# Finer-grained handoffs in the conditioning pipeline, biases loaded as rows and transposed on the PE, and reordered scale, hidden-layer, residual and store work

A Trainium2 kernel in raw Bass, reviewed for correctness before it was run.

## The reference

~~~python
import numpy as np
import jax
import jax.numpy as jnp
def _softmax(x, axis=-1):
    return jax.nn.softmax(x, axis=axis)
def _gelu(x):
    return jax.nn.gelu(x, approximate=True)
def _silu(x):
    return jax.nn.silu(x)
def _sigmoid(x):
    return jax.nn.sigmoid(x)
def _layernorm(x, axis=-1, eps=1e-05):
    m = jnp.mean(x, axis=axis, keepdims=True)
    v = jnp.var(x, axis=axis, keepdims=True)
    return (x - m) / jnp.sqrt(v + eps)
def _scatter_add(tgt, idx, src, axis=0):
    return tgt.at[idx].add(src)
def _segment_sum(src, seg, n):
    return jax.ops.segment_sum(src, seg, n)
kernel_name = 'mk_adaln_ffn_d1_seqx_r8_f71a4a'
def setup_inputs(seed: int=0):
    np.random.seed(seed)
    _w = jnp.asarray
    def _rec_inputs():
        import jax
        import jax.numpy as jnp
        _rk = jax.random.key(seed)
        x = -8.015e-05 + 0.9999 * jax.random.normal(jax.random.fold_in(_rk, 1), (128, 32, 256), jnp.float32)
        _lenS = 32 - jax.random.randint(jax.random.fold_in(_rk, 7), (128,), 0, max(1, 32 // 4) + 1, jnp.int32)
        _lenS2 = 32 - jax.random.randint(jax.random.fold_in(_rk, 8), (128,), 0, max(1, 32 // 4) + 1, jnp.int32)
        cond_1024 = 0.00191187 + 0.999416 * jax.random.normal(jax.random.fold_in(_rk, 11), (128, 128), jnp.float32)
        return (x, cond_1024)
    x, cond_1024 = _rec_inputs()
    def _L0_cond_setup():
        import jax, jax.numpy as jnp
        import numpy as np
        B, N, V_DIM, Q_DIM = (32, 100, 256, 128)
        key = jax.random.key(seed)
        k1, k2, k3, k4 = jax.random.split(key, 4)
        v = jax.random.normal(k1, (B, N, V_DIM), dtype=jnp.float32)
        q = jax.random.normal(k2, (B, Q_DIM), dtype=jnp.float32)
        W3 = jax.random.normal(k3, (Q_DIM, V_DIM), dtype=jnp.float32) * (1.0 / np.sqrt(Q_DIM))
        b3 = jnp.zeros((V_DIM,), dtype=jnp.float32)
        W2 = jax.random.normal(k4, (V_DIM, V_DIM), dtype=jnp.float32) * (1.0 / np.sqrt(V_DIM))
        b2 = jnp.zeros((V_DIM,), dtype=jnp.float32)
        return {'v': v, 'q': q, 'W3': W3, 'b3': b3, 'W2': W2, 'b2': b2}
    _L0_cond_all = _L0_cond_setup()
    _L0_cond_in = {k: v for k, v in _L0_cond_all.items() if k in ('W3', 'b3', 'W2', 'b2')}
    del _L0_cond_all
    def _L0_ffn_setup():
        import jax, jax.numpy as jnp
        import numpy as np
        D_MODEL = 256
        HIDDEN = int(2 * D_MODEL * 4 / 3)
        def ternary_quant(w):
            s = jnp.mean(jnp.abs(w))
            q = jnp.clip(jnp.round(w / s), -1.0, 1.0) * s
            return w + jax.lax.stop_gradient(q - w)
        key = jax.random.key(seed)
        k0, k1, k2, k3 = jax.random.split(key, 4)
        x = jax.random.normal(k0, (4, 512, D_MODEL), dtype=jnp.float32)
        std_in = 1.0 / np.sqrt(D_MODEL)
        std_h = 1.0 / np.sqrt(HIDDEN)
        w1 = jax.random.uniform(k1, (HIDDEN, D_MODEL), jnp.float32, -std_in, std_in)
        w3 = jax.random.uniform(k2, (HIDDEN, D_MODEL), jnp.float32, -std_in, std_in)
        w2 = jax.random.uniform(k3, (D_MODEL, HIDDEN), jnp.float32, -std_h, std_h)
        return {'x': x, 'w1': w1, 'w3': w3, 'w2': w2}
    _L0_ffn_all = _L0_ffn_setup()
    _L0_ffn_in = {k: v for k, v in _L0_ffn_all.items() if k in ('w1', 'w3', 'w2')}
    del _L0_ffn_all
    return {'x': x, 'cond_1024': cond_1024, 'L0_cond_W3': _L0_cond_in['W3'], 'L0_cond_b3': _L0_cond_in['b3'], 'L0_cond_W2': _L0_cond_in['W2'], 'L0_cond_b2': _L0_cond_in['b2'], 'L0_ffn_w1': _L0_ffn_in['w1'], 'L0_ffn_w3': _L0_ffn_in['w3'], 'L0_ffn_w2': _L0_ffn_in['w2']}
def reference(x, cond_1024, L0_cond_W3, L0_cond_b3, L0_cond_W2, L0_cond_b2, L0_ffn_w1, L0_ffn_w3, L0_ffn_w2):
    import jax
    import jax.numpy as jnp
    def _L0_cond_ref(v, q, W3, b3, W2, b2):
        import jax, jax.numpy as jnp
        import numpy as np
        B, N, V_DIM, Q_DIM = (32, 100, 256, 128)
        q_emb = jax.nn.relu(q @ W3 + b3)
        n = v.shape[1]
        v_sum = jnp.sum(v, axis=1, keepdims=True)
        x = (n * v + v_sum) * q_emb[:, None, :]
        return jax.nn.relu(x @ W2 + b2)
    def _L0_ffn_ref(x, w1, w3, w2):
        import jax, jax.numpy as jnp
        import numpy as np
        D_MODEL = 256
        HIDDEN = int(2 * D_MODEL * 4 / 3)
        def ternary_quant(w):
            s = jnp.mean(jnp.abs(w))
            q = jnp.clip(jnp.round(w / s), -1.0, 1.0) * s
            return w + jax.lax.stop_gradient(q - w)
        w1q = ternary_quant(w1)
        w3q = ternary_quant(w3)
        w2q = ternary_quant(w2)
        h1 = jnp.einsum('bsd,hd->bsh', x, w1q)
        h3 = jnp.einsum('bsd,hd->bsh', x, w3q)
        g = jax.nn.silu(h1) * h3
        return jnp.einsum('bsh,dh->bsd', g, w2q)
    x = x + _L0_ffn_ref(_L0_cond_ref(x, cond_1024, L0_cond_W3, L0_cond_b3, L0_cond_W2, L0_cond_b2), L0_ffn_w1, L0_ffn_w3, L0_ffn_w2)
    return x
_drawn_inputs = setup_inputs
def setup_inputs(seed=0):
    import zlib
    import numpy as np
    out = dict(_drawn_inputs(seed))
    spreads = {'L0_cond_b3': (0.0, 0.1), 'L0_cond_b2': (0.0, 0.8)}
    factors = {}
    for name, (base, spread) in spreads.items():
        noise = np.random.default_rng([zlib.crc32(name.encode()), seed]).standard_normal(out[name].shape)
        drawn = base * np.exp(spread * noise) if base else spread * noise
        out[name] = jnp.asarray(drawn.astype(out[name].dtype))
    for name, factor in factors.items():
        out[name] = (out[name] * factor).astype(out[name].dtype)
    return out
~~~

## The kernel before

This version passed the check below.

~~~python
from contextlib import ExitStack
import concourse.bass as bass
from concourse import mybir
F32 = mybir.dt.float32
F32R = mybir.dt.float32r
BF16 = mybir.dt.bfloat16
ALU = mybir.AluOpType
ACT = mybir.ActivationFunctionType
AX = mybir.AxisListType
P = 128
BANK = 512
def adaln_ternary_ffn_kernel(nc, x, cond, W3, b3, W2, b2, w1, w3, w2, out):
    B, S, D = x.shape
    Q = cond.shape[1]
    H = w1.shape[0]
    DC = D // P
    HC = H // P
    HR = H - HC * P
    HR2 = 64
    RM = HR2 + HR
    STEPS = HC + 1
    GT = BANK
    NG = B * S // GT
    GB = GT // S
    TT = GT // P
    W_COUNT = float(H * D)
    assert B == P and Q == P and HR <= 32 + 10 and 2 * HR <= P and NG == 8 and GT % S == 0
    x_v = x.rearrange("b s d -> (b s) d").rearrange("(g t p) d -> g p t d", t=TT, p=P)
    out_v = out.rearrange("b s d -> (b s) d").rearrange("(g t p) d -> g p t d", t=TT, p=P)
    with ExitStack() as ctx:
        def sb(name, shape, dt):
            return ctx.enter_context(nc.sbuf_tensor(name, shape, dt))
        def sem(name):
            return ctx.enter_context(nc.semaphore(name))
        cond_sb = sb("cond_sb", [P, Q], F32)
        condT = sb("condT", [P, B], F32)
        W3_sb = sb("W3_sb", [P, D], F32)
        W2_sb = sb("W2_sb", [P, DC, D], F32)
        b3_sb = sb("b3_sb", [P, DC], F32)
        b2_sb = sb("b2_sb", [P, DC], F32)
        qT = sb("qT", [P, NG, DC, GB], F32)
        w1_sb = sb("w1_sb", [P, STEPS, D], F32)
        w3_sb = sb("w3_sb", [P, STEPS, D], F32)
        w2_sb = sb("w2_sb", [P, DC, H], F32)
        w1_t = sb("w1_t", [P, STEPS, D], BF16)
        w3_t = sb("w3_t", [P, STEPS, D], BF16)
        w2_t = sb("w2_t", [P, DC, H], BF16)
        below = sb("below", [P, STEPS * D], BF16)
        abs_sums = sb("abs_sums", [P, 6], F32)
        scales = sb("scales", [P, 3], F32)
        limits = sb("limits", [P, 3], F32)
        neg_limits = sb("neg_limits", [P, 3], F32)
        inverse = sb("inverse", [P, 3], F32)
        checked = sb("checked", [P, 3], F32)
        out_scale = sb("out_scale", [P, 1], F32)
        T13 = sb("T13", [P, DC, 2 * HC * P + P], F32R)
        T2 = sb("T2", [P, STEPS, D], F32R)
        ident = sb("ident", [P, P], F32)
        ident16 = sb("ident16", [P, P], BF16)
        ones = sb("ones", [P, P], F32)
        xs = [sb(f"xs{u}", [P, TT, D], F32) for u in range(2)]
        vsum = [sb(f"vsum{u}", [P, DC, GB], F32) for u in range(2)]
        y = [sb(f"y{u}", [P, DC, GT], F32) for u in range(2)]
        x1 = [sb(f"x1{u}", [P, DC, GT], F32) for u in range(2)]
        ct = [sb(f"ct{u}", [P, DC, GT], F32) for u in range(2)]
        c_hi = sb("c_hi", [P, NG, DC, GT], F32R)
        c_lo = sb("c_lo", [P, NG, DC, GT], F32R)
        silu = [y[u][:, 0, :] for u in range(2)]
        gf = [y[0][:, 1, :], y[1][:, 1, :], x1[0][:, 0, :]]
        g_hi = [sb(f"g_hi{j}", [P, GT], F32R) for j in range(HC)]
        g_lo = [sb(f"g_lo{j}", [P, GT], F32R) for j in range(HC)]
        g_rest = sb("g_rest", [P, GT], F32R)
        xo = sb("xo", [P, NG, TT, D], F32)
        bank = ctx.enter_context(nc.psum_tensor("bank", [P, 8, BANK], F32))
        xT = [bank[:, 2 * u:2 * u + DC, :] for u in range(2)]
        z = [bank[:, 4 + c, :] for c in range(DC)]
        h1 = [bank[:, 2 * s, :] for s in range(3)]
        h3 = [bank[:, 2 * s + 1, :] for s in range(3)]
        o = [bank[:, 6 + b, :].rearrange("p (t d) -> p t d", t=2) for b in range(TT // 2)]
        condT_ps = bank[:, 4, 0:B]
        qT_ps = bank[:, 5, 0:DC * B].rearrange("p (c b) -> p c b", c=DC)
        sums_ps = bank[:, 6, 0:6]
        w_ps = [bank[:, 6 + b, :].bitcast(BF16) for b in range(2)]
        got_cond, got_W3, got_W2, got_b = sem("got_cond"), sem("got_W3"), sem("got_W2"), sem("got_b")
        got_w1, got_w3, got_w2 = sem("got_w1"), sem("got_w3"), sem("got_w2")
        got_xs = [sem(f"got_xs{u}") for u in range(2)]
        got_xo = sem("got_xo")
        stored = sem("stored")
        const_ready = sem("const_ready")
        zero_ready = sem("zero_ready")
        condT_done, condT_copied, q_done, q_ready = (sem("condT_done"), sem("condT_copied"), sem("q_done"),
                                                     sem("q_ready"))
        abs_done, sums_done, scale_step = sem("abs_done"), sem("sums_done"), sem("scale_step")
        below_done, ternary_done = sem("below_done"), sem("ternary_done")
        wT_done, wT_copied = sem("wT_done"), sem("wT_copied")
        xT_done = sem("xT_done")
        vsum_done = sem("vsum_done")
        y_done = sem("y_done")
        x1_done = sem("x1_done")
        z_done = sem("z_done")
        ct_done = sem("ct_done")
        c_hi_done = sem("c_hi_done")
        ct_free = sem("ct_free")
        h1_done, h3_done = sem("h1_done"), sem("h3_done")
        silu_done, g_done, g_hi_done, g_lo_done = sem("silu_done"), sem("g_done"), sem("g_hi_done"), sem("g_lo_done")
        o_done = [sem(f"o_done{b}") for b in range(2)]
        o_read = [sem(f"o_read{b}") for b in range(2)]
        block = ctx.enter_context(nc.Block())
        def group_batches(ap):
            return ap.rearrange("p c (b s) -> p (c b) s", s=S)
        def over_sequence(ap):
            return ap.unsqueeze(2).broadcast_to([P, DC * GB, S])
        def at(g):
            return g if isinstance(g, int) else bass.ds(g, 1)
        def group_of(tensor, g):
            return tensor[:, g] if isinstance(g, int) else \
                tensor[:, bass.ds(g, 1)].rearrange("p a c n -> p (a c) n")
        def rows_of(j):
            return slice(0, P) if j < HC else slice(0, HR)
        def later(g, j, by):
            return (g, j + by) if j + by < STEPS else (g + 1, j + by - STEPS)
        def h3_of(j):
            return h3[j % 3]
        @block.sync
        def _(sp):
            sp.sem_inc(ct_free, 2)
            sp.dma_start(cond_sb[:], cond).then_inc(got_cond, 16)
            sp.dma_start(W3_sb[:], W3).then_inc(got_W3, 16)
            sp.dma_start(xs[0][:], x_v[0]).then_inc(got_xs[0], 16)
            sp.dma_start(W2_sb[:], W2.rearrange("(c p) n -> p c n", p=P)).then_inc(got_W2, 16)
            sp.dma_start(xs[1][:], x_v[1]).then_inc(got_xs[1], 16)
            for w_sb, w, got in ((w1_sb, w1, got_w1), (w3_sb, w3, got_w3)):
                sp.dma_start(w_sb[:, 0:HC, :], w[0:HC * P, :].rearrange("(j p) d -> p j d", p=P)).then_inc(got, 16)
                sp.dma_start(w_sb[0:HR, HC, :], w[HC * P:H, :]).then_inc(got, 16)
            sp.dma_start(w2_sb[:], w2.rearrange("(c p) h -> p c h", p=P)).then_inc(got_w2, 16)
            with sp.Fori(0, NG // 2 - 1) as i:
                for u in range(2):
                    sp.wait_ge(xT_done, i * 2 + u + 1)
                    sp.dma_start(xs[u][:], x_v[bass.ds(i * 2 + u + 2, 1)].rearrange("a p t d -> p (a t) d")
                                 ).then_inc(got_xs[u], 16)
            for g in range(NG):
                sp.dma_start(xo[:, g], x_v[g]).then_inc(got_xo, 16)
            with sp.Fori(0, NG) as g:
                sp.wait_ge(o_read[0], g + 1)
                sp.wait_ge(o_read[1], g + 1)
                sp.dma_start(out_v[bass.ds(g, 1)].rearrange("a p t d -> p (a t) d"),
                             xo[:, bass.ds(g, 1)].rearrange("p a t d -> p (a t) d")).then_inc(stored, 16)
            sp.wait_ge(stored, 16 * NG)
        @block.gpsimd
        def _(pool):
            for c in range(DC):
                pool.dma_start(b3_sb[:, c:c + 1], b3[c * P:(c + 1) * P].rearrange("(p a) -> p a", a=1)).then_inc(got_b, 16)
                pool.dma_start(b2_sb[:, c:c + 1], b2[c * P:(c + 1) * P].rearrange("(p a) -> p a", a=1)).then_inc(got_b, 16)
            nc.gpsimd.memset(ident[:], 0.0).then_inc(const_ready, 1)
            pool.wait_ge(const_ready, 1)
            nc.gpsimd.affine_select(out=ident[:], in_=ident[:], compare_op=ALU.not_equal, fill=1.0, base=0,
                                    pattern=[[-1, P]], channel_multiplier=1).then_inc(const_ready, 1)
            pool.wait_ge(const_ready, 2)
            nc.gpsimd.tensor_copy(ident16[:], ident[:]).then_inc(const_ready, 1)
            nc.gpsimd.memset(ones[:], 1.0).then_inc(const_ready, 1)
            nc.gpsimd.memset(abs_sums[:], 0.0).then_inc(zero_ready, 1)
            nc.gpsimd.memset(T13[:, :, 2 * HC * P:].bitcast(F32), 0.0).then_inc(zero_ready, 1)
            nc.gpsimd.memset(T2[:, HC, :].bitcast(F32), 0.0).then_inc(zero_ready, 1)
            nc.gpsimd.memset(g_rest[:].bitcast(F32), 0.0).then_inc(zero_ready, 1)
            def scale_by_q(g, u):
                pool.wait_ge(y_done, g + 1)
                qg = group_of(qT, g)
                nc.gpsimd.tensor_tensor(group_batches(x1[u][:]), group_batches(y[u][:]),
                                        over_sequence(qg.rearrange("p c b -> p (c b)")), ALU.mult).then_inc(x1_done, 1)
            pool.wait_ge(q_ready, DC)
            with pool.Fori(0, NG // 2) as i:
                for u in range(2):
                    scale_by_q(i * 2 + u, u)
        @block.scalar
        def _(act):
            act.wait_ge(condT_done, 1)
            nc.scalar.copy(condT[:], condT_ps).then_inc(condT_copied, 1)
            act.wait_ge(got_b, 16 * 4)
            act.wait_ge(q_done, DC)
            for c in range(DC):
                nc.scalar.activation(qT[:, :, c, :], qT_ps[:, c, :].rearrange("p (g b) -> p g b", b=GB), ACT.Relu,
                                     bias=b3_sb[:, c:c + 1]).then_inc(q_ready, 1)
            act.wait_ge(zero_ready, 1)
            n = 0
            for k, (w_sb, got) in enumerate(((w1_sb, got_w1), (w3_sb, got_w3))):
                act.wait_ge(got, 32)
                for part, col in ((w_sb[:, 0:HC, :], 2 * k), (w_sb[0:HR, HC:STEPS, :], 2 * k + 1)):
                    rows = part.shape[0]
                    if n:
                        act.wait_ge(abs_done, n)
                    nc.scalar.activation(below[0:rows, 0:part.shape[1] * D].rearrange("p (j d) -> p j d", d=D), part,
                                         ACT.Abs, accum_out=abs_sums[0:rows, col:col + 1]).then_inc(abs_done, 1)
                    n += 1
            act.wait_ge(got_w2, 16)
            act.wait_ge(abs_done, n)
            nc.scalar.activation(below[:, 0:DC * H], w2_sb[:].rearrange("p c h -> p (c h)"), ACT.Abs,
                                 accum_out=abs_sums[:, 4:5]).then_inc(abs_done, 1)
            def relu_and_hi(g, u):
                act.wait_ge(ct_free, g + 1)
                for c in range(DC):
                    act.wait_ge(z_done, g * DC + c + 1)
                    nc.scalar.activation(ct[u][:, c, :], z[c], ACT.Relu, bias=b2_sb[:, c:c + 1]).then_inc(ct_done, 1)
                act.wait_ge(ct_done, g * DC + DC)
                nc.scalar.copy(group_of(c_hi, g), ct[u][:]).then_inc(c_hi_done, 1)
            with act.Fori(0, NG // 4) as i:
                for u in range(2):
                    relu_and_hi(i * 2 + u, u)
            for g in range(NG // 2, NG - 2):
                relu_and_hi(g, g % 2)
            act.wait_ge(zero_ready, 4)
            for k in range(2):
                act.wait_ge(wT_done, k + 1)
                for c in range(DC):
                    nc.scalar.copy(T13[:, c, k * HC * P:(k + 1) * HC * P], w_ps[c][:, 0:HC * P])
                    nc.scalar.copy(T13[:, c, 2 * HC * P + k * HR2:2 * HC * P + k * HR2 + HR],
                                   w_ps[c][:, HC * P:H]).then_inc(wT_copied, 1)
            for g in range(NG - 2, NG):
                relu_and_hi(g, g % 2)
            act.wait_ge(wT_done, 3)
            half = STEPS // 2
            nc.scalar.copy(T2[:, 0:half, :], w_ps[0][:, 0:half * D].rearrange("p (j d) -> p j d", d=D)
                           ).then_inc(wT_copied, 1)
            nc.scalar.copy(T2[:, half:HC, :], w_ps[1][:, 0:(HC - half) * D].rearrange("p (j d) -> p j d", d=D)
                           ).then_inc(wT_copied, 1)
            for row in (0, HR2):
                nc.scalar.copy(T2[row:row + HR, HC, :], w_ps[1][0:HR, (HC - half) * D:STEPS * D - half * D]
                               ).then_inc(wT_copied, 1)
            def silu_step(g, j):
                r = rows_of(j)
                act.wait_ge(h1_done, g * STEPS + j + 1)
                nc.scalar.activation(silu[j % 2][r], h1[j % 3][r], ACT.Silu, scale=checked[r, 0:1]
                                     ).then_inc(silu_done, 1)
            def hi_step(g, j):
                act.wait_ge(g_done, g * STEPS + j + 1)
                nc.scalar.copy(g_hi[j][:] if j < HC else g_rest[0:HR, :], gf[j % 3][rows_of(j)]).then_inc(g_hi_done, 1)
            act.wait_ge(scale_step, 5)
            silu_step(0, 0)
            with act.Fori(0, NG - 1) as g:
                for j in range(STEPS):
                    silu_step(*later(g, j, 1))
                    hi_step(g, j)
            for j in range(STEPS):
                if j + 1 < STEPS:
                    silu_step(NG - 1, j + 1)
                hi_step(NG - 1, j)
        @block.tensor
        def _(pe):
            pe.wait_ge(got_cond, 16)
            pe.wait_ge(const_ready, 4)
            pe.transpose(condT_ps, cond_sb[:], ident[:]).then_inc(condT_done, 1)
            pe.wait_ge(got_W3, 16)
            pe.wait_ge(condT_copied, 1)
            for c in range(DC):
                pe.matmul(qT_ps[:, c, :], W3_sb[:, c * P:(c + 1) * P], condT[:], start=True, stop=True
                          ).then_inc(q_done, 1)
            def transpose_x(u, load):
                pe.wait_ge(got_xs[u], load * 16 + 16)
                for c in range(DC):
                    for t in range(TT):
                        last = pe.transpose(xT[u][:, c, t * P:(t + 1) * P], xs[u][:, t, c * P:(c + 1) * P], ident[:])
                last.then_inc(xT_done, 1)
            def project_c(g, u):
                pe.wait_ge(x1_done, g + 1)
                pe.wait_ge(ct_done, g * DC)
                for c in range(DC):
                    for k in range(DC):
                        last = pe.matmul(z[c], W2_sb[:, k, c * P:(c + 1) * P], x1[u][:, k, :],
                                         start=(k == 0), stop=(k == DC - 1))
                    last.then_inc(z_done, 1)
            transpose_x(0, 0)
            transpose_x(1, 0)
            pe.wait_ge(abs_done, 5)
            pe.matmul(sums_ps[:, 0:5], ones[:], abs_sums[:, 0:5], start=True, stop=True).then_inc(sums_done, 1)
            pe.wait_ge(got_W2, 16)
            pe.wait_ge(q_ready, DC)
            with pe.Fori(0, NG // 4) as i:
                for u in range(2):
                    project_c(i * 2 + u, u)
                    pe.wait_ge(y_done, i * 2 + u + 1)
                    transpose_x(u, i + 1)
            for g in range(NG // 2, NG - 2):
                project_c(g, g % 2)
                pe.wait_ge(y_done, g + 1)
                transpose_x(g % 2, g // 2 + 1)
            def transpose_w(k, w_t):
                pe.wait_ge(ternary_done, k + 1)
                for c in range(DC):
                    pe.wait_ge(scale_step, 1) if k == 0 else pe.wait_ge(wT_copied, c + 1)
                    for j in range(STEPS):
                        rows = P if j < HC else HR
                        last = pe.transpose(w_ps[c][:, j * P:j * P + rows], w_t[0:rows, j, c * P:(c + 1) * P],
                                            ident16[0:rows, 0:rows])
                last.then_inc(wT_done, 1)
            transpose_w(0, w1_t)
            transpose_w(1, w3_t)
            project_c(NG - 2, 0)
            project_c(NG - 1, 1)
            pe.wait_ge(ternary_done, 3)
            pe.wait_ge(wT_copied, 2 * DC)
            half = STEPS // 2
            for j in range(STEPS):
                rows = P if j < HC else HR
                for c in range(DC):
                    last = pe.transpose(w_ps[j // half][0:rows, (j % half) * D + c * P:(j % half) * D + (c + 1) * P],
                                        w2_t[:, c, j * P:j * P + rows], ident16[:])
            last.then_inc(wT_done, 1)
            def hidden_step(g, j):
                w = P if j < HC else RM
                products = [(h1, j * P, h1_done), (h3, (HC + j) * P, h3_done)] if j < HC else \
                    [(h1, 2 * HC * P, h1_done)]
                passes = [(k, part) for k in range(DC) for part in (c_hi, c_lo)]
                for dst, col, done in products:
                    for i, (k, part) in enumerate(passes):
                        moving = part[:, at(g), k, :]
                        last = pe.matmul(dst[j % 3][0:w, :], T13[:, k, col:col + w], moving,
                                         start=(i == 0), stop=(i == len(passes) - 1))
                    last.then_inc(done, 1)
            def output_step(g, j):
                pe.wait_ge(g_lo_done, g * STEPS + j + 1)
                parts = [(g_hi[j], P), (g_lo[j], P)] if j < HC else [(g_rest, RM)]
                for b in range(TT // 2):
                    if j == 0:
                        pe.wait_ge(o_read[b], g)
                    for i, (part, rows) in enumerate(parts):
                        for t in range(2):
                            col = (2 * b + t) * P
                            last = pe.matmul(o[b][:, t, :], part[0:rows, col:col + P], T2[0:rows, j, :],
                                             start=(j == 0 and i == 0 and t == 0), stop=(j == HC),
                                             skip_group_check=True)
                    if j == HC:
                        last.then_inc(o_done[b], 1)
            pe.wait_ge(y_done, NG)
            pe.wait_ge(ct_done, NG * DC)
            pe.wait_ge(wT_copied, 2 * DC + 4)
            pe.wait_ge(ct_free, 2 + 1)
            hidden_step(0, 0)
            hidden_step(0, 1)
            with pe.Fori(0, NG - 1) as g:
                for j in range(STEPS):
                    if j == STEPS - 2:
                        pe.wait_ge(ct_free, g + 2 + 2)
                    pe.wait_ge(g_done, g * STEPS + j)
                    hidden_step(*later(g, j, 2))
                    output_step(g, j)
            for j in range(STEPS):
                if j + 2 < STEPS:
                    pe.wait_ge(g_done, (NG - 1) * STEPS + j)
                    hidden_step(NG - 1, j + 2)
                output_step(NG - 1, j)
        @block.vector
        def _(dve):
            def sum_and_add(g, u):
                dve.wait_ge(xT_done, g + 1)
                nc.vector.tensor_reduce(vsum[u][:].rearrange("p c b -> p (c b)"), group_batches(xT[u]), AX.X, ALU.add
                                        ).then_inc(vsum_done, 1)
                dve.wait_ge(vsum_done, g + 1)
                nc.vector.scalar_tensor_tensor(
                    out=group_batches(y[u][:]), in0=group_batches(xT[u]), scalar=float(S),
                    in1=over_sequence(vsum[u][:].rearrange("p c b -> p (c b)")), op0=ALU.mult, op1=ALU.add
                ).then_inc(y_done, 1)
            def lo_of_c(g, u):
                dve.wait_ge(c_hi_done, g + 1)
                nc.vector.tensor_tensor(group_of(c_lo, g), ct[u][:], group_of(c_hi, g).bitcast(F32), ALU.subtract
                                        ).then_inc(ct_free, 1)
            def ternary(k, w_sb, w_t, n, col):
                w, t = (a[:].rearrange("p a b -> p (a b)") for a in (w_sb, w_t))
                rows = [(0, P, 0, HC * D), (0, HR, HC * D, STEPS * D)] if k < 2 else [(0, P, 0, DC * H)]
                for r0, r1, a, b in rows:
                    nc.vector.tensor_scalar(below[r0:r1, a:b], w[r0:r1, a:b], neg_limits[r0:r1, col:col + 1], None,
                                            ALU.is_lt).then_inc(below_done, 1)
                dve.wait_ge(below_done, n)
                for i, (r0, r1, a, b) in enumerate(rows):
                    last = nc.vector.scalar_tensor_tensor(
                        out=t[r0:r1, a:b], in0=w[r0:r1, a:b], scalar=limits[r0:r1, col:col + 1],
                        in1=below[r0:r1, a:b], op0=ALU.is_gt, op1=ALU.subtract)
                last.then_inc(ternary_done, 1)
            sum_and_add(0, 0)
            sum_and_add(1, 1)
            dve.wait_ge(sums_done, 1)
            nc.vector.tensor_copy(abs_sums[:, 0:5], sums_ps[:, 0:5]).then_inc(scale_step, 1)
            dve.wait_ge(scale_step, 1)
            nc.vector.tensor_scalar(scales[:, 0:1], abs_sums[:, 0:1], abs_sums[:, 1:2], 1.0 / W_COUNT, ALU.add, ALU.mult)
            nc.vector.tensor_scalar(scales[:, 1:2], abs_sums[:, 2:3], abs_sums[:, 3:4], 1.0 / W_COUNT, ALU.add, ALU.mult)
            nc.vector.tensor_scalar(scales[:, 2:3], abs_sums[:, 4:5], 1.0 / W_COUNT, None, ALU.mult
                                    ).then_inc(scale_step, 1)
            dve.wait_ge(scale_step, 2)
            nc.vector.tensor_scalar(limits[:], scales[:], 0.5, None, ALU.mult)
            nc.vector.tensor_scalar(neg_limits[:], scales[:], -0.5, None, ALU.mult).then_inc(scale_step, 1)
            dve.wait_ge(scale_step, 3)
            nc.vector.reciprocal(inverse[:], scales[:]).then_inc(scale_step, 1)
            dve.wait_ge(scale_step, 4)
            nc.vector.scalar_tensor_tensor(out=checked[:], in0=inverse[:], scalar=0.0, in1=scales[:],
                                           op0=ALU.mult, op1=ALU.add).then_inc(scale_step, 1)
            dve.wait_ge(scale_step, 5)
            nc.vector.tensor_tensor(out_scale[:], checked[:, 1:2], checked[:, 2:3], ALU.mult).then_inc(scale_step, 1)
            with dve.Fori(0, NG // 4) as i:
                for u in range(2):
                    sum_and_add(i * 2 + u + 2, u)
                    lo_of_c(i * 2 + u, u)
            ternary(0, w1_sb, w1_t, 2, 0)
            sum_and_add(NG - 2, 0)
            ternary(1, w3_sb, w3_t, 4, 1)
            sum_and_add(NG - 1, 1)
            lo_of_c(NG - 4, 0)
            lo_of_c(NG - 3, 1)
            ternary(2, w2_sb, w2_t, 5, 2)
            lo_of_c(NG - 2, 0)
            lo_of_c(NG - 1, 1)
            def g_step(g, j):
                n, r = g * STEPS + j, rows_of(j)
                dve.wait_ge(silu_done, n + 1)
                if not (isinstance(g, int) and n < 3):
                    dve.wait_ge(g_lo_done, n - 2)
                if j < HC:
                    dve.wait_ge(h3_done, g * HC + j + 1)
                nc.vector.tensor_tensor(gf[j % 3][r], silu[j % 2][r], h3_of(j)[r] if j < HC else h1[j % 3][HR2:RM, :], ALU.mult
                                        ).then_inc(g_done, 1)
            def lo_step(g, j):
                dve.wait_ge(g_hi_done, g * STEPS + j + 1)
                hi = g_hi[j][:] if j < HC else g_rest[0:HR, :]
                lo = g_lo[j][:] if j < HC else g_rest[HR2:RM, :]
                nc.vector.tensor_tensor(lo, gf[j % 3][rows_of(j)], hi.bitcast(F32), ALU.subtract).then_inc(g_lo_done, 1)
            def residual(g):
                dve.wait_ge(got_xo, 16 * NG)
                for b in range(TT // 2):
                    dve.wait_ge(o_done[b], g + 1)
                    xg = xo[:, at(g), 2 * b:2 * b + 2, :]
                    xg = xg if isinstance(g, int) else xg.rearrange("p a t d -> p (a t) d")
                    nc.vector.scalar_tensor_tensor(out=xg, in0=o[b], scalar=out_scale[:, 0:1], in1=xg,
                                                   op0=ALU.mult, op1=ALU.add).then_inc(o_read[b], 1)
            g_step(0, 0)
            g_step(0, 1)
            lo_step(0, 0)
            with dve.Fori(0, NG - 1) as g:
                for j in range(STEPS):
                    g_step(*later(g, j, 2))
                    lo_step(*later(g, j, 1))
                residual(g)
            for j in range(STEPS):
                if j + 2 < STEPS:
                    g_step(NG - 1, j + 2)
                if j + 1 < STEPS:
                    lo_step(NG - 1, j + 1)
            residual(NG - 1)
_INS = ["x", "cond_1024", "L0_cond_W3", "L0_cond_b3", "L0_cond_W2", "L0_cond_b2", "L0_ffn_w1", "L0_ffn_w3", "L0_ffn_w2"]
_OUTS = [((128, 32, 256), "float32")]
def kernel(**inputs):
    import numpy as _np
    import concourse.bacc as _bacc
    from concourse import mybir as _mybir
    from concourse.bass_utils import run_bass_kernel_spmd as _run
    nc = _bacc.Bacc("TRN2", target_bir_lowering=False, num_devices=1)
    arrays, args = {}, []
    for name in _INS:
        a = _np.ascontiguousarray(inputs[name])
        arrays[f"in_{name}_dram"] = a
        args.append(nc.dram_tensor(f"in_{name}_dram", a.shape, _mybir.dt.from_np(a.dtype), kind="ExternalInput").ap())
    for i, (shape, dtype) in enumerate(_OUTS):
        dt = _mybir.dt.from_np(_np.dtype(dtype))
        args.append(nc.dram_tensor(f"out_{i}_dram", shape, dt, kind="ExternalOutput").ap())
    adaln_ternary_ffn_kernel(nc, *args)
    r = _run(nc, [arrays], core_ids=[0])
    return r.results[0]["out_0_dram"]
~~~

## The change

The change aims to shorten the stalls between engines. The x pipeline (transpose, sequence sum, q scaling, W2 projection) now hands over one 128-column chunk at a time instead of a whole group, and each z bank has its own "read" semaphore. The biases arrive as four contiguous rows and share the cond transpose's PSUM bank and its copy, and a dummy Silu is issued early. The scale arithmetic moves behind the first four groups, the first hidden steps start before the last T2 copies, and the residual and the output store are split by output bank.

~~~diff
--- before.py
+++ after.py
@@ -32,13 +32,15 @@
             return ctx.enter_context(nc.sbuf_tensor(name, shape, dt))
         def sem(name):
             return ctx.enter_context(nc.semaphore(name))
         cond_sb = sb("cond_sb", [P, Q], F32)
-        condT = sb("condT", [P, B], F32)
+        b_rows = sb("b_rows", [2 * DC, P], F32)
+        condT_b = sb("condT_b", [P, B + 2 * DC], F32)
+        condT = condT_b[:, 0:B]
+        b3_col = [condT_b[:, B + c:B + c + 1] for c in range(DC)]
+        b2_col = [condT_b[:, B + DC + c:B + DC + c + 1] for c in range(DC)]
         W3_sb = sb("W3_sb", [P, D], F32)
         W2_sb = sb("W2_sb", [P, DC, D], F32)
-        b3_sb = sb("b3_sb", [P, DC], F32)
-        b2_sb = sb("b2_sb", [P, DC], F32)
         qT = sb("qT", [P, NG, DC, GB], F32)
         w1_sb = sb("w1_sb", [P, STEPS, D], F32)
         w3_sb = sb("w3_sb", [P, STEPS, D], F32)
         w2_sb = sb("w2_sb", [P, DC, H], F32)
@@ -76,9 +78,9 @@
         z = [bank[:, 4 + c, :] for c in range(DC)]
         h1 = [bank[:, 2 * s, :] for s in range(3)]
         h3 = [bank[:, 2 * s + 1, :] for s in range(3)]
         o = [bank[:, 6 + b, :].rearrange("p (t d) -> p t d", t=2) for b in range(TT // 2)]
-        condT_ps = bank[:, 4, 0:B]
+        condT_b_ps = bank[:, 4, 0:B + 2 * DC]
         qT_ps = bank[:, 5, 0:DC * B].rearrange("p (c b) -> p c b", c=DC)
         sums_ps = bank[:, 6, 0:6]
         w_ps = [bank[:, 6 + b, :].bitcast(BF16) for b in range(2)]
         got_cond, got_W3, got_W2, got_b = sem("got_cond"), sem("got_W3"), sem("got_W2"), sem("got_b")
@@ -97,20 +99,20 @@
         vsum_done = sem("vsum_done")
         y_done = sem("y_done")
         x1_done = sem("x1_done")
         z_done = sem("z_done")
-        ct_done = sem("ct_done")
+        z_read = [sem(f"z_read{c}") for c in range(DC)]
         c_hi_done = sem("c_hi_done")
         ct_free = sem("ct_free")
         h1_done, h3_done = sem("h1_done"), sem("h3_done")
         silu_done, g_done, g_hi_done, g_lo_done = sem("silu_done"), sem("g_done"), sem("g_hi_done"), sem("g_lo_done")
         o_done = [sem(f"o_done{b}") for b in range(2)]
         o_read = [sem(f"o_read{b}") for b in range(2)]
         block = ctx.enter_context(nc.Block())
-        def group_batches(ap):
-            return ap.rearrange("p c (b s) -> p (c b) s", s=S)
+        def by_batch(ap):
+            return ap.rearrange("p (b s) -> p b s", s=S)
         def over_sequence(ap):
-            return ap.unsqueeze(2).broadcast_to([P, DC * GB, S])
+            return ap.unsqueeze(2).broadcast_to([P, GB, S])
         def at(g):
             return g if isinstance(g, int) else bass.ds(g, 1)
         def group_of(tensor, g):
             return tensor[:, g] if isinstance(g, int) else \
@@ -134,24 +136,21 @@
                 sp.dma_start(w_sb[0:HR, HC, :], w[HC * P:H, :]).then_inc(got, 16)
             sp.dma_start(w2_sb[:], w2.rearrange("(c p) h -> p c h", p=P)).then_inc(got_w2, 16)
             with sp.Fori(0, NG // 2 - 1) as i:
                 for u in range(2):
-                    sp.wait_ge(xT_done, i * 2 + u + 1)
+                    sp.wait_ge(xT_done, (i * 2 + u + 1) * DC)
                     sp.dma_start(xs[u][:], x_v[bass.ds(i * 2 + u + 2, 1)].rearrange("a p t d -> p (a t) d")
                                  ).then_inc(got_xs[u], 16)
-            for g in range(NG):
-                sp.dma_start(xo[:, g], x_v[g]).then_inc(got_xo, 16)
+            sp.dma_start(xo[:], x_v.rearrange("g p t d -> p g t d")).then_inc(got_xo, 16)
             with sp.Fori(0, NG) as g:
-                sp.wait_ge(o_read[0], g + 1)
-                sp.wait_ge(o_read[1], g + 1)
-                sp.dma_start(out_v[bass.ds(g, 1)].rearrange("a p t d -> p (a t) d"),
-                             xo[:, bass.ds(g, 1)].rearrange("p a t d -> p (a t) d")).then_inc(stored, 16)
-            sp.wait_ge(stored, 16 * NG)
+                for b in range(TT // 2):
+                    sp.wait_ge(o_read[b], g + 1)
+                    sp.dma_start(out_v[bass.ds(g, 1), :, 2 * b:2 * b + 2].rearrange("a p t d -> p (a t) d"),
+                                 xo[:, bass.ds(g, 1), 2 * b:2 * b + 2].rearrange("p a t d -> p (a t) d")
+                                 ).then_inc(stored, 16)
+            sp.wait_ge(stored, 16 * NG * (TT // 2))
         @block.gpsimd
         def _(pool):
-            for c in range(DC):
-                pool.dma_start(b3_sb[:, c:c + 1], b3[c * P:(c + 1) * P].rearrange("(p a) -> p a", a=1)).then_inc(got_b, 16)
-                pool.dma_start(b2_sb[:, c:c + 1], b2[c * P:(c + 1) * P].rearrange("(p a) -> p a", a=1)).then_inc(got_b, 16)
             nc.gpsimd.memset(ident[:], 0.0).then_inc(const_ready, 1)
             pool.wait_ge(const_ready, 1)
             nc.gpsimd.affine_select(out=ident[:], in_=ident[:], compare_op=ALU.not_equal, fill=1.0, base=0,
                                     pattern=[[-1, P]], channel_multiplier=1).then_inc(const_ready, 1)
@@ -162,25 +161,31 @@
             nc.gpsimd.memset(T13[:, :, 2 * HC * P:].bitcast(F32), 0.0).then_inc(zero_ready, 1)
             nc.gpsimd.memset(T2[:, HC, :].bitcast(F32), 0.0).then_inc(zero_ready, 1)
             nc.gpsimd.memset(g_rest[:].bitcast(F32), 0.0).then_inc(zero_ready, 1)
             def scale_by_q(g, u):
-                pool.wait_ge(y_done, g + 1)
-                qg = group_of(qT, g)
-                nc.gpsimd.tensor_tensor(group_batches(x1[u][:]), group_batches(y[u][:]),
-                                        over_sequence(qg.rearrange("p c b -> p (c b)")), ALU.mult).then_inc(x1_done, 1)
+                for c in range(DC):
+                    pool.wait_ge(y_done, g * DC + c + 1)
+                    nc.gpsimd.tensor_tensor(by_batch(x1[u][:, c, :]), by_batch(y[u][:, c, :]),
+                                            over_sequence(group_of(qT, g)[:, c, :]), ALU.mult).then_inc(x1_done, 1)
             pool.wait_ge(q_ready, DC)
-            with pool.Fori(0, NG // 2) as i:
+            for g in range(2):
+                scale_by_q(g, g)
+            with pool.Fori(1, NG // 2) as i:
                 for u in range(2):
+                    pool.wait_ge(z_done, (i * 2 + u - 1) * DC)
                     scale_by_q(i * 2 + u, u)
         @block.scalar
         def _(act):
+            act.dma_start(b_rows[0:DC, :], b3.rearrange("(c p) -> c p", p=P)).then_inc(got_b, 16)
+            act.dma_start(b_rows[DC:2 * DC, :], b2.rearrange("(c p) -> c p", p=P)).then_inc(got_b, 16)
+            act.wait_ge(const_ready, 2)
+            nc.scalar.activation(below[:, 0:1], ident[:, 0:1], ACT.Silu)
             act.wait_ge(condT_done, 1)
-            nc.scalar.copy(condT[:], condT_ps).then_inc(condT_copied, 1)
-            act.wait_ge(got_b, 16 * 4)
+            nc.scalar.copy(condT_b[:], condT_b_ps).then_inc(condT_copied, 1)
             act.wait_ge(q_done, DC)
             for c in range(DC):
                 nc.scalar.activation(qT[:, :, c, :], qT_ps[:, c, :].rearrange("p (g b) -> p g b", b=GB), ACT.Relu,
-                                     bias=b3_sb[:, c:c + 1]).then_inc(q_ready, 1)
+                                     bias=b3_col[c]).then_inc(q_ready, 1)
             act.wait_ge(zero_ready, 1)
             n = 0
             for k, (w_sb, got) in enumerate(((w1_sb, got_w1), (w3_sb, got_w3))):
                 act.wait_ge(got, 32)
@@ -198,10 +203,10 @@
             def relu_and_hi(g, u):
                 act.wait_ge(ct_free, g + 1)
                 for c in range(DC):
                     act.wait_ge(z_done, g * DC + c + 1)
-                    nc.scalar.activation(ct[u][:, c, :], z[c], ACT.Relu, bias=b2_sb[:, c:c + 1]).then_inc(ct_done, 1)
-                act.wait_ge(ct_done, g * DC + DC)
+                    nc.scalar.activation(ct[u][:, c, :], z[c], ACT.Relu, bias=b2_col[c]).then_inc(z_read[c], 1)
+                act.wait_ge(z_read[DC - 1], g + 1)
                 nc.scalar.copy(group_of(c_hi, g), ct[u][:]).then_inc(c_hi_done, 1)
             with act.Fori(0, NG // 4) as i:
                 for u in range(2):
                     relu_and_hi(i * 2 + u, u)
@@ -246,43 +251,47 @@
         @block.tensor
         def _(pe):
             pe.wait_ge(got_cond, 16)
             pe.wait_ge(const_ready, 4)
-            pe.transpose(condT_ps, cond_sb[:], ident[:]).then_inc(condT_done, 1)
+            pe.transpose(condT_b_ps[:, 0:B], cond_sb[:], ident[:])
+            pe.wait_ge(got_b, 16 * 2)
+            pe.transpose(condT_b_ps[:, B:B + 2 * DC], b_rows[:], ident[0:2 * DC, 0:2 * DC]).then_inc(condT_done, 1)
             pe.wait_ge(got_W3, 16)
             pe.wait_ge(condT_copied, 1)
             for c in range(DC):
-                pe.matmul(qT_ps[:, c, :], W3_sb[:, c * P:(c + 1) * P], condT[:], start=True, stop=True
+                pe.matmul(qT_ps[:, c, :], W3_sb[:, c * P:(c + 1) * P], condT, start=True, stop=True
                           ).then_inc(q_done, 1)
             def transpose_x(u, load):
                 pe.wait_ge(got_xs[u], load * 16 + 16)
                 for c in range(DC):
                     for t in range(TT):
                         last = pe.transpose(xT[u][:, c, t * P:(t + 1) * P], xs[u][:, t, c * P:(c + 1) * P], ident[:])
-                last.then_inc(xT_done, 1)
-            def project_c(g, u):
-                pe.wait_ge(x1_done, g + 1)
-                pe.wait_ge(ct_done, g * DC)
-                for c in range(DC):
-                    for k in range(DC):
-                        last = pe.matmul(z[c], W2_sb[:, k, c * P:(c + 1) * P], x1[u][:, k, :],
-                                         start=(k == 0), stop=(k == DC - 1))
-                    last.then_inc(z_done, 1)
+                    last.then_inc(xT_done, 1)
+            def project_c(g, u, c):
+                pe.wait_ge(z_read[c], g)
+                for k in range(DC):
+                    if c == 0:
+                        pe.wait_ge(x1_done, g * DC + k + 1)
+                    last = pe.matmul(z[c], W2_sb[:, k, c * P:(c + 1) * P], x1[u][:, k, :],
+                                     start=(k == 0), stop=(k == DC - 1))
+                last.then_inc(z_done, 1)
             transpose_x(0, 0)
             transpose_x(1, 0)
-            pe.wait_ge(abs_done, 5)
-            pe.matmul(sums_ps[:, 0:5], ones[:], abs_sums[:, 0:5], start=True, stop=True).then_inc(sums_done, 1)
             pe.wait_ge(got_W2, 16)
             pe.wait_ge(q_ready, DC)
             with pe.Fori(0, NG // 4) as i:
                 for u in range(2):
-                    project_c(i * 2 + u, u)
-                    pe.wait_ge(y_done, i * 2 + u + 1)
+                    project_c(i * 2 + u, u, 0)
+                    pe.wait_ge(y_done, (i * 2 + u + 1) * DC)
                     transpose_x(u, i + 1)
+                    project_c(i * 2 + u, u, 1)
+            pe.wait_ge(abs_done, 5)
+            pe.matmul(sums_ps[:, 0:5], ones[:], abs_sums[:, 0:5], start=True, stop=True).then_inc(sums_done, 1)
             for g in range(NG // 2, NG - 2):
-                project_c(g, g % 2)
-                pe.wait_ge(y_done, g + 1)
+                project_c(g, g % 2, 0)
+                pe.wait_ge(y_done, (g + 1) * DC)
                 transpose_x(g % 2, g // 2 + 1)
+                project_c(g, g % 2, 1)
             def transpose_w(k, w_t):
                 pe.wait_ge(ternary_done, k + 1)
                 for c in range(DC):
                     pe.wait_ge(scale_step, 1) if k == 0 else pe.wait_ge(wT_copied, c + 1)
@@ -291,11 +300,13 @@
                         last = pe.transpose(w_ps[c][:, j * P:j * P + rows], w_t[0:rows, j, c * P:(c + 1) * P],
                                             ident16[0:rows, 0:rows])
                 last.then_inc(wT_done, 1)
             transpose_w(0, w1_t)
+            project_c(NG - 2, 0, 0)
+            project_c(NG - 2, 0, 1)
             transpose_w(1, w3_t)
-            project_c(NG - 2, 0)
-            project_c(NG - 1, 1)
+            project_c(NG - 1, 1, 0)
+            project_c(NG - 1, 1, 1)
             pe.wait_ge(ternary_done, 3)
             pe.wait_ge(wT_copied, 2 * DC)
             half = STEPS // 2
             for j in range(STEPS):
@@ -328,14 +339,15 @@
                                              start=(j == 0 and i == 0 and t == 0), stop=(j == HC),
                                              skip_group_check=True)
                     if j == HC:
                         last.then_inc(o_done[b], 1)
-            pe.wait_ge(y_done, NG)
-            pe.wait_ge(ct_done, NG * DC)
-            pe.wait_ge(wT_copied, 2 * DC + 4)
             pe.wait_ge(ct_free, 2 + 1)
+            pe.wait_ge(y_done, NG * DC)
             hidden_step(0, 0)
             hidden_step(0, 1)
+            for c in range(DC):
+                pe.wait_ge(z_read[c], NG)
+            pe.wait_ge(wT_copied, 2 * DC + 4)
             with pe.Fori(0, NG - 1) as g:
                 for j in range(STEPS):
                     if j == STEPS - 2:
                         pe.wait_ge(ct_free, g + 2 + 2)
@@ -349,16 +361,17 @@
                 output_step(NG - 1, j)
         @block.vector
         def _(dve):
             def sum_and_add(g, u):
-                dve.wait_ge(xT_done, g + 1)
-                nc.vector.tensor_reduce(vsum[u][:].rearrange("p c b -> p (c b)"), group_batches(xT[u]), AX.X, ALU.add
-                                        ).then_inc(vsum_done, 1)
-                dve.wait_ge(vsum_done, g + 1)
-                nc.vector.scalar_tensor_tensor(
-                    out=group_batches(y[u][:]), in0=group_batches(xT[u]), scalar=float(S),
-                    in1=over_sequence(vsum[u][:].rearrange("p c b -> p (c b)")), op0=ALU.mult, op1=ALU.add
-                ).then_inc(y_done, 1)
+                for c in range(DC):
+                    dve.wait_ge(xT_done, g * DC + c + 1)
+                    nc.vector.tensor_reduce(vsum[u][:, c, :], by_batch(xT[u][:, c, :]), AX.X, ALU.add
+                                            ).then_inc(vsum_done, 1)
+                for c in range(DC):
+                    dve.wait_ge(vsum_done, g * DC + c + 1)
+                    nc.vector.scalar_tensor_tensor(
+                        out=by_batch(y[u][:, c, :]), in0=by_batch(xT[u][:, c, :]), scalar=float(S),
+                        in1=over_sequence(vsum[u][:, c, :]), op0=ALU.mult, op1=ALU.add).then_inc(y_done, 1)
             def lo_of_c(g, u):
                 dve.wait_ge(c_hi_done, g + 1)
                 nc.vector.tensor_tensor(group_of(c_lo, g), ct[u][:], group_of(c_hi, g).bitcast(F32), ALU.subtract
                                         ).then_inc(ct_free, 1)
@@ -375,8 +388,12 @@
                         in1=below[r0:r1, a:b], op0=ALU.is_gt, op1=ALU.subtract)
                 last.then_inc(ternary_done, 1)
             sum_and_add(0, 0)
             sum_and_add(1, 1)
+            with dve.Fori(0, NG // 4) as i:
+                for u in range(2):
+                    sum_and_add(i * 2 + u + 2, u)
+                    lo_of_c(i * 2 + u, u)
             dve.wait_ge(sums_done, 1)
             nc.vector.tensor_copy(abs_sums[:, 0:5], sums_ps[:, 0:5]).then_inc(scale_step, 1)
             dve.wait_ge(scale_step, 1)
             nc.vector.tensor_scalar(scales[:, 0:1], abs_sums[:, 0:1], abs_sums[:, 1:2], 1.0 / W_COUNT, ALU.add, ALU.mult)
@@ -392,12 +409,8 @@
             nc.vector.scalar_tensor_tensor(out=checked[:], in0=inverse[:], scalar=0.0, in1=scales[:],
                                            op0=ALU.mult, op1=ALU.add).then_inc(scale_step, 1)
             dve.wait_ge(scale_step, 5)
             nc.vector.tensor_tensor(out_scale[:], checked[:, 1:2], checked[:, 2:3], ALU.mult).then_inc(scale_step, 1)
-            with dve.Fori(0, NG // 4) as i:
-                for u in range(2):
-                    sum_and_add(i * 2 + u + 2, u)
-                    lo_of_c(i * 2 + u, u)
             ternary(0, w1_sb, w1_t, 2, 0)
             sum_and_add(NG - 2, 0)
             ternary(1, w3_sb, w3_t, 4, 1)
             sum_and_add(NG - 1, 1)
@@ -419,30 +432,32 @@
                 dve.wait_ge(g_hi_done, g * STEPS + j + 1)
                 hi = g_hi[j][:] if j < HC else g_rest[0:HR, :]
                 lo = g_lo[j][:] if j < HC else g_rest[HR2:RM, :]
                 nc.vector.tensor_tensor(lo, gf[j % 3][rows_of(j)], hi.bitcast(F32), ALU.subtract).then_inc(g_lo_done, 1)
-            def residual(g):
-                dve.wait_ge(got_xo, 16 * NG)
-                for b in range(TT // 2):
-                    dve.wait_ge(o_done[b], g + 1)
-                    xg = xo[:, at(g), 2 * b:2 * b + 2, :]
-                    xg = xg if isinstance(g, int) else xg.rearrange("p a t d -> p (a t) d")
-                    nc.vector.scalar_tensor_tensor(out=xg, in0=o[b], scalar=out_scale[:, 0:1], in1=xg,
-                                                   op0=ALU.mult, op1=ALU.add).then_inc(o_read[b], 1)
+            def residual(g, b):
+                dve.wait_ge(o_done[b], g + 1)
+                xg = xo[:, at(g), 2 * b:2 * b + 2, :]
+                xg = xg if isinstance(g, int) else xg.rearrange("p a t d -> p (a t) d")
+                nc.vector.scalar_tensor_tensor(out=xg, in0=o[b], scalar=out_scale[:, 0:1], in1=xg,
+                                               op0=ALU.mult, op1=ALU.add).then_inc(o_read[b], 1)
+            dve.wait_ge(got_xo, 16)
             g_step(0, 0)
             g_step(0, 1)
             lo_step(0, 0)
             with dve.Fori(0, NG - 1) as g:
                 for j in range(STEPS):
                     g_step(*later(g, j, 2))
+                    if j == STEPS - 1:
+                        residual(g, 0)
                     lo_step(*later(g, j, 1))
-                residual(g)
+                residual(g, 1)
             for j in range(STEPS):
                 if j + 2 < STEPS:
                     g_step(NG - 1, j + 2)
                 if j + 1 < STEPS:
                     lo_step(NG - 1, j + 1)
-            residual(NG - 1)
+            for b in range(TT // 2):
+                residual(NG - 1, b)
 _INS = ["x", "cond_1024", "L0_cond_W3", "L0_cond_b3", "L0_cond_W2", "L0_cond_b2", "L0_ffn_w1", "L0_ffn_w3", "L0_ffn_w2"]
 _OUTS = [((128, 32, 256), "float32")]
 def kernel(**inputs):
     import numpy as _np
~~~

## The check

The check is the build for the chip, then a run in the instruction-level simulator with its race detector on. The run must end, and the outputs must be finite and agree with the reference within bounds. The ways it can end:

A. it passes
B. a data race: two accesses to the same memory (SBUF, PSUM or DRAM) that nothing orders, a PSUM bank conflict among them
C. a semaphore race: a wait that different increments can meet, or an increment or clear that is not ordered with a wait and can change what the wait sees
D. deadlock or hang: instructions wait on each other for ever, whether the build finds the cycle, the simulator stops, or the run times out
E. NaN or inf turns up in an output or on the way
F. wrong values: finite, but they differ from the reference by more than the check allows
G. a read of memory that was never written or still holds another tile's data, or an access out of bounds
H. the build refuses the kernel: no space, an operand or instruction that the hardware rules do not allow, or a check of the builder such as low-precision accumulation
I. the chip stops the program with an error

## The review, before the run

Constants: DC=2, HC=5, HR=42, STEPS=6, NG=8, TT=4, GB=16.

**x1 reuse (highest risk).** Group g's transposes now sit between `project_c(g-2,u,0)` and `project_c(g-2,u,1)`. `y_done` therefore no longer proves that the PE has finished with `x1[u]`. The Pool adds `pool.wait_ge(z_done, (i * 2 + u - 1) * DC)`. For g=2 that is 2, and for g=7 it is 12, so both projections of g-2 are complete. Groups 0 and 1 are peeled and write fresh buffers. Safe.

**y and vsum reuse.** DVE rewrites `y[u]` after `xT_done` of group g. The PE issues those transposes after `project_c(g-2,u,0)`, which waited for both k values of `x1_done`, so the Pool has read both halves. `vsum[u]` is ordered through `y_done`, the PE and `xT_done`.

**xT banks.** Chunk c of `xT[u]` is bank 2u+c, so DVE can reduce chunk 0 while the PE fills chunk 1. Refill waits for `y_done` (g+1)*DC. The SP reload of xs waits for `(i * 2 + u + 1) * DC`. Both match two increments per group.

**z banks 4 and 5.** `z_read[c] >= g` guards each bank. The c_hi copy waits for `z_read[DC-1]`, and the other Relu finished earlier on the same engine. The previous version already relies on such in-order completion, for `scales` and T13.

**Bias path.** `got_b` receives 2×16 and the PE waits for 32. Columns 128–129 are b3 and 130–131 are b2, matching `b3_col` and `b2_col`. The second transpose into bank 4 leaves the first one's data intact. The bias reads follow `q_done`, which follows `condT_copied`.

**Dummy Silu into `below`.** The later Abs overwrites that column. Silu, copy, `condT_copied`, `q_done` and Abs form a chain, so this write-after-write is ordered.

**Early hidden steps.** `hidden_step(0,0)` and `(0,1)` use banks 0–3, freed by `y_done` 16. T13 was covered by `wT_copied` 4 before the w2 transposes, and c_lo group 0 by `ct_free` 3. Banks 4/5 and 6/7 are first touched inside the loop, after `z_read` 8 and `wT_copied` 8. The aliases silu and gf over y and x1 are safe: `h1_done` follows every projection, and those waited for `x1_done` 16.

**Deadlock.** DVE runs s2, lo0, s3, lo1, s4, lo2, s5, lo3. s5 needs `project_c(3,1,0)`, hence relu(2), hence `ct_free` 3, hence lo0, which has run. Relu(4) and relu(5) need lo2 and lo3, both before the `sums_done` wait. `abs_done` 5 comes from ACT before any `relu_and_hi`.

`transpose_w(1)` now follows group 6, which needs relu(5) and sum_and_add(6); neither waits on it. Group 7 needs relu(6), after the T13 copies and lo4. All close.

**Residual split.** `residual(g, 0)` waits for output_step(g,5), which needs lo(g,5) from j=4 and hidden(g+1,1). Neither needs lo(g+1,0), so there is no cycle. Output_step(g+1,0) needs lo(g+1,0), `o_read[0]`, then `o_read[1]`, which DVE produces in an order that satisfies it. The two halves are banks 6 and 7.

**Stores.** Two DMAs per group give 16*8*2=256, matching the last wait. The `(a t)` grouping with a of size 1 and half of t already works in the old residual.

**Space, names, numerics.** SBUF totals about 208,000 bytes per partition. The Trainium skill's SBUF page leaves about 208 KiB (212,992 bytes) usable, so the added row buffer fits. No reference to `ct_done`, `b3_sb`, `b2_sb` or `group_batches` remains. The arithmetic is unchanged.

**Least trust.** The single load `sp.dma_start(xo[:], x_v.rearrange("g p t d -> p g t d"))` is a four-dimensional pattern. Its g stride 131072 is four times its t stride 32768, so it folds to 128×32×256, the same kind of pattern as the weight loads. The SBUF side is contiguous per partition. Only a builder that refuses to fold would reject it.

A 86%, B 4%, C 1%, D 2%, E 1%, F 1%, G 1%, H 3%, I 1%.

Forecast: A.

## The result

The version passed the check.

## An earlier try

An earlier version of this change failed with a data race:

~~~text
RaceCondition: Single-core race (core 0)
WRITE(x10) without proper synchronization with prior op READ(x10) which is PE instruction #31, but this WRITE is only synchronized with PE instructions through #30.
Prior Instruction I-464 :  PE Matmult wait:S[z_read1]>=R[PE_tmp_430] out=[dt.float32@bank_set+2560:[[4096, 128], [1, 512]]] in=[dt.float32@x10_set:[[1024, 128], [1, 512]], dt.float32@W2_sb_set+128:[[512, 128], [1, 128]]] start_tensor_calc=True stop_tensor_calc=False tile_size=(128, 128) tile_position=(0, 0) 
Current Instruction I-156 :  PL TensorTensor out=[dt.float32@x10_set:[[1024, 128], [1, 512]]] in=[dt.float32@y0_set:[[1024, 128], [1, 512]], dt.float32@qT_set:R[Pool_tmp_161][[256, 128], [1, 16], [0, 32]]] op=AluOpType.mult  update:S[x1_done]++1
~~~

From that version to this one:

~~~diff
--- before.py
+++ after.py
@@ -167,8 +167,11 @@
                     nc.gpsimd.tensor_tensor(by_batch(x1[u][:, c, :]), by_batch(y[u][:, c, :]),
                                             over_sequence(group_of(qT, g)[:, c, :]), ALU.mult).then_inc(x1_done, 1)
             pool.wait_ge(q_ready, DC)
-            with pool.Fori(0, NG // 2) as i:
+            for g in range(2):
+                scale_by_q(g, g)
+            with pool.Fori(1, NG // 2) as i:
                 for u in range(2):
+                    pool.wait_ge(z_done, (i * 2 + u - 1) * DC)
                     scale_by_q(i * 2 + u, u)
         @block.scalar
         def _(act):
~~~

## Why

**The Pool's overwrite of `x1[u]`.** The earlier try decides this place. Its printed diff differs from the passing version only in the Pool's group loop, and it failed with a race.

The prior instruction in the message waits on `S[z_read1]`, writes bank offset 2560 (5 × 512, so `z[1]`) and has `stop_tensor_calc=False`. It is the k=0 matmul of a `project_c(…, 0, 1)`. The current instruction is the Pool's multiply into chunk 0 of `x1[0]`.

The PE numbers fit group 0 if matmuls and transposes are counted from one:
- two opening transposes and two qT matmuls: 4
- sixteen x transposes: 20
- `project_c(0,0,0)`: 22
- the eight transposes of group 2: 30
- the first matmul of `project_c(0,0,1)`: #31

The Pool's group-2 write waits for `y_done` 5. DVE reaches that only after both reductions, the second of which waits for `xT_done` 6. So `y_done` covers the PE through #30 and no further.

In the kernel before the change, the whole of `project_c` stood ahead of `transpose_x`, and a wait on `y_done` alone was enough. Moving `project_c(i * 2 + u, u, 1)` behind the transposes took that cover away.

The passing version adds `pool.wait_ge(z_done, (i * 2 + u - 1) * DC)`. For g=2 the value is 2, which covers both projections of group 0. For g=7 it is 12, which covers groups 0 to 5. The Trainium skill's TensorE page says matmuls complete in program order, so the increment on the k=1 matmul covers the k=0 one. Using (g−2)·DC would give 0 at g=2 and restore the race. Using (g+1)·DC would wait for the group's own projection, which needs this write. Neither is run.

**y and the xT banks.** DVE rewrites `y[u]` for group g+2 after transposes that follow `project_c(g,u,0)`. That call waits for `x1_done` at g·DC+1 and g·DC+2, so the Pool has read both chunks. The refill of `xT[u]` waits for `y_done` at `(i * 2 + u + 1) * DC`. That wait is not the refill's only cover: `project_c(g,u,0)` has already waited for `x1_done` g·DC+2, which the Pool raises after `y_done` has reached (g+1)·DC. The SP reload of `xs[u]` has no second cover: keeping the old value `i * 2 + u + 1` on its `xT_done` wait would let the reload overwrite `xs[u]` before the PE has read all of it; not run.

**z banks.** Each bank has its own count: `pe.wait_ge(z_read[c], g)` against one increment per group from its Relu. The value reaches 8 and is waited for before the hidden loop touches banks 4 and 5.

**Early hidden steps.** Steps 0 and 1 use only banks 0 to 3, freed by `pe.wait_ge(y_done, NG * DC)`. T13 was covered by `wT_copied` 4 before the w2 transposes. `ct_free` starts at 2, so 3 means c_lo of group 0 is written.

**Residual and store.** Each half is one PSUM bank with its own `o_read[b]`. The final wait is 16·8·2 = 256, matching two stores per group. The load of `xo` became one DMA, and its wait fell to 16 with it.

**What the evidence does not settle.** The pass shows that all these places hold together. Only the Pool wait was tested by leaving it out. No timing is shown, so whether the change is faster is unknown.

## On a chip

The copy into `c_hi` now waits only for the second Relu's increment (`act.wait_ge(z_read[DC - 1], g + 1)`), where the old wait counted both, so it leans on ScalarE finishing the first Relu's write first. The Trainium skill's PSUM page says the ScalarE queue is strict FIFO, but nothing shown tests this completion order on a chip. Speed and any difference in Silu or float32r rounding on hardware are also open; no chip run is shown.

## The review in hindsight

The forecast was right. The deciding step was the first one: "`y_done` therefore no longer proves that the PE has finished with `x1[u]`", closed by evaluating the new Pool wait to 2 at g=2 and 12 at g=7. The earlier try shows a race at this place, and the pass with the added wait shows that the race is closed.

One weakness is the ranking. "Least trust" went to the folding of the `xo` load, a place the review had already worked through with strides, and which the build accepted. The `c_hi` copy, whose wait now counts one Relu instead of two, was closed by pointing to the in-order completion that the previous version already uses; that step held in this check, and its order on a chip is not shown.

## What to carry to other kernels

When a consumer's step is split and a later producer step is moved between the halves, every wait that used that later step as proof of the whole must be looked at again. Here `y_done` stopped covering the second projection, and the run without a separate `z_done` wait raced. Evaluate the new wait at its first and last trip, and check that it names the last reader without waiting for the writer's own group. Where a semaphore changes from one increment per group to one per chunk, rescale every wait on it.
